# Rescheduling of the latent-value turns in the preparation phase, with Pool work reordered around the opening

A Trainium2 kernel in raw Bass, reviewed for correctness before it was run.

## The reference

~~~python
import numpy as np
import jax
import jax.numpy as jnp
def _softmax(x, axis=-1):
    return jax.nn.softmax(x, axis=axis)
def _gelu(x):
    return jax.nn.gelu(x, approximate=True)
def _silu(x):
    return jax.nn.silu(x)
def _sigmoid(x):
    return jax.nn.sigmoid(x)
def _layernorm(x, axis=-1, eps=1e-05):
    m = jnp.mean(x, axis=axis, keepdims=True)
    v = jnp.var(x, axis=axis, keepdims=True)
    return (x - m) / jnp.sqrt(v + eps)
def _scatter_add(tgt, idx, src, axis=0):
    return tgt.at[idx].add(src)
def _segment_sum(src, seg, n):
    return jax.ops.segment_sum(src, seg, n)
kernel_name = 'mk_decoder_preln_d1_seqx_r4_3ccc3a'
def setup_inputs(seed: int=0):
    np.random.seed(seed)
    _w = jnp.asarray
    def _rec_inputs():
        import jax
        import jax.numpy as jnp
        _rk = jax.random.key(seed)
        x = -7.109e-05 + 0.9999 * jax.random.normal(jax.random.fold_in(_rk, 1), (16, 128, 1024), jnp.float32)
        _lenS = 128 - jax.random.randint(jax.random.fold_in(_rk, 7), (16,), 0, max(1, 128 // 4) + 1, jnp.int32)
        _lenS2 = 128 - jax.random.randint(jax.random.fold_in(_rk, 8), (16,), 0, max(1, 128 // 4) + 1, jnp.int32)
        _ctx_4096P = jax.random.normal(jax.random.fold_in(_rk, 11), (16, 16, 1024), jnp.float32)
        _ctx_4096c = jax.random.dirichlet(jax.random.fold_in(_rk, 511), 0.3 * jnp.ones((16,), jnp.float32), (16, 128))
        _ctx_4096t = jnp.einsum('bsk,bkd->bsd', _ctx_4096c, _ctx_4096P)
        _ctx_4096t = _ctx_4096t * jax.lax.rsqrt(jnp.mean(jnp.square(_ctx_4096t)) + 1e-12) * 0.953939
        ctx_4096 = -0.00010331 + 0.999899 * (_ctx_4096t + 0.3 * jax.random.normal(jax.random.fold_in(_rk, 611), (16, 128, 1024), jnp.float32))
        return (x, ctx_4096)
    x, ctx_4096 = _rec_inputs()
    def _L0_attn_setup():
        import jax, jax.numpy as jnp
        import numpy as np
        B, S, D = (1, 512, 1024)
        H = 32
        QL = 384
        KVL = 128
        DN = 128
        DR = 64
        DV = 128
        BASE = 10000.0
        FACTOR = 40.0
        BFAST, BSLOW = (32.0, 1.0)
        OLD_CTX = 4096.0
        MSCALE = 1.0
        def _yarn_inv_freq():
            freqs = 1.0 / BASE ** (jnp.arange(0, DR, 2, dtype=jnp.float32) / DR)
            wavelengths = 2.0 * jnp.pi / freqs
            ramp = jnp.clip((wavelengths / OLD_CTX - BSLOW) / (BFAST - BSLOW), 0.0, 1.0)
            scale = 1.0 - ramp + ramp * FACTOR
            return (freqs / scale, MSCALE)
        def _apply_rope(x, inv_freq, mscale):
            seq = x.shape[-2]
            pos = jnp.arange(seq, dtype=jnp.float32)
            f = jnp.concatenate([pos[:, None] * inv_freq[None, :]] * 2, axis=-1)
            cos = jnp.cos(f) * mscale
            sin = jnp.sin(f) * mscale
            half = DR // 2
            x1, x2 = (x[..., :half], x[..., half:])
            c1, c2 = (cos[:, :half], cos[:, half:])
            s2 = sin[:, half:]
            return jnp.concatenate([x1 * c1 - x2 * s2, x1 * s2 + x2 * c2], axis=-1)
        key = jax.random.key(seed)
        ks = jax.random.split(key, 10)
        def glorot(k, shape):
            lim = np.sqrt(6.0 / (shape[0] + shape[1])).astype(np.float32)
            return jax.random.uniform(k, shape, jnp.float32, -lim, lim)
        return {'hidden_states': jax.random.normal(ks[0], (B, S, D), jnp.float32), 'w_q_down': glorot(ks[1], (D, QL)), 'w_q_up_nope': glorot(ks[2], (QL, H * DN)), 'w_q_up_rope': glorot(ks[3], (QL, H * DR)), 'w_kv_down': glorot(ks[4], (D, KVL)), 'w_k_rope': glorot(ks[5], (D, DR)), 'w_uk': glorot(ks[6], (H * DN, KVL)), 'w_uv': glorot(ks[7], (H * DV, KVL)), 'w_out': glorot(ks[8], (H * DV, D))}
    _L0_attn_all = _L0_attn_setup()
    _L0_attn_in = {k: v for k, v in _L0_attn_all.items() if k in ('w_q_down', 'w_q_up_nope', 'w_q_up_rope', 'w_kv_down', 'w_k_rope', 'w_uk', 'w_uv', 'w_out')}
    del _L0_attn_all
    def _L0_xattn_setup():
        import jax, jax.numpy as jnp
        import numpy as np
        key = jax.random.key(seed)
        k1, k2 = jax.random.split(key)
        B, Lq, Lk, D = (16, 256, 512, 1024)
        query = jax.random.normal(k1, (B, Lq, D), dtype=jnp.float32)
        key_t = jax.random.normal(k2, (B, Lk, D), dtype=jnp.float32)
        return {'query': query, 'key': key_t}
    _L0_xattn_all = _L0_xattn_setup()
    _L0_xattn_in = {k: v for k, v in _L0_xattn_all.items() if k in ()}
    del _L0_xattn_all
    def _L0_ffn_setup():
        import jax, jax.numpy as jnp
        import numpy as np
        import math
        D = 1024
        TOKENS = (4, 512)
        P = 0.8
        def conn_dense(kernel, x):
            w = jnp.where(kernel, jnp.asarray(1.0, x.dtype), jnp.asarray(-1.0, x.dtype))
            return x @ w
        def ei_dense(x, kernel, scale, p):
            in_dim = x.shape[-1]
            ne = round(in_dim * p)
            x_exc = x[..., :ne]
            x_inh = x[..., ne:]
            xx = jnp.concatenate([x_exc, -p / (1.0 - p) * x_inh], axis=-1)
            return scale * conn_dense(kernel, xx)
        key = jax.random.key(seed)
        ks = jax.random.split(key, 4)
        x = jax.random.normal(ks[0], (*TOKENS, D), dtype=jnp.float32)
        k0 = jax.random.bernoulli(ks[1], 0.5, (D, D))
        k1 = jax.random.bernoulli(ks[2], 0.5, (D, D))
        k2 = jax.random.bernoulli(ks[3], 0.5, (D, D))
        s = jnp.asarray(1.0 / math.sqrt(D), dtype=jnp.float32)
        return {'x': x, 'k0': k0, 's0': s, 'k1': k1, 's1': s, 'k2': k2, 's2': s}
    _L0_ffn_all = _L0_ffn_setup()
    _L0_ffn_in = {k: v for k, v in _L0_ffn_all.items() if k in ('k0', 's0', 'k1', 's1', 'k2', 's2')}
    del _L0_ffn_all
    return {'x': x, 'ctx_4096': ctx_4096, 'L0_attn_w_q_down': _L0_attn_in['w_q_down'], 'L0_attn_w_q_up_nope': _L0_attn_in['w_q_up_nope'], 'L0_attn_w_q_up_rope': _L0_attn_in['w_q_up_rope'], 'L0_attn_w_kv_down': _L0_attn_in['w_kv_down'], 'L0_attn_w_k_rope': _L0_attn_in['w_k_rope'], 'L0_attn_w_uk': _L0_attn_in['w_uk'], 'L0_attn_w_uv': _L0_attn_in['w_uv'], 'L0_attn_w_out': _L0_attn_in['w_out'], 'L0_ffn_k0': _L0_ffn_in['k0'], 'L0_ffn_s0': _L0_ffn_in['s0'], 'L0_ffn_k1': _L0_ffn_in['k1'], 'L0_ffn_s1': _L0_ffn_in['s1'], 'L0_ffn_k2': _L0_ffn_in['k2'], 'L0_ffn_s2': _L0_ffn_in['s2']}
def reference(x, ctx_4096, L0_attn_w_q_down, L0_attn_w_q_up_nope, L0_attn_w_q_up_rope, L0_attn_w_kv_down, L0_attn_w_k_rope, L0_attn_w_uk, L0_attn_w_uv, L0_attn_w_out, L0_ffn_k0, L0_ffn_s0, L0_ffn_k1, L0_ffn_s1, L0_ffn_k2, L0_ffn_s2):
    import jax
    import jax.numpy as jnp
    def _L0_attn_ref(hidden_states, w_q_down, w_q_up_nope, w_q_up_rope, w_kv_down, w_k_rope, w_uk, w_uv, w_out):
        import jax, jax.numpy as jnp
        import numpy as np
        B, S, D = (1, 512, 1024)
        H = 32
        QL = 384
        KVL = 128
        DN = 128
        DR = 64
        DV = 128
        BASE = 10000.0
        FACTOR = 40.0
        BFAST, BSLOW = (32.0, 1.0)
        OLD_CTX = 4096.0
        MSCALE = 1.0
        def _yarn_inv_freq():
            freqs = 1.0 / BASE ** (jnp.arange(0, DR, 2, dtype=jnp.float32) / DR)
            wavelengths = 2.0 * jnp.pi / freqs
            ramp = jnp.clip((wavelengths / OLD_CTX - BSLOW) / (BFAST - BSLOW), 0.0, 1.0)
            scale = 1.0 - ramp + ramp * FACTOR
            return (freqs / scale, MSCALE)
        def _apply_rope(x, inv_freq, mscale):
            seq = x.shape[-2]
            pos = jnp.arange(seq, dtype=jnp.float32)
            f = jnp.concatenate([pos[:, None] * inv_freq[None, :]] * 2, axis=-1)
            cos = jnp.cos(f) * mscale
            sin = jnp.sin(f) * mscale
            half = DR // 2
            x1, x2 = (x[..., :half], x[..., half:])
            c1, c2 = (cos[:, :half], cos[:, half:])
            s2 = sin[:, half:]
            return jnp.concatenate([x1 * c1 - x2 * s2, x1 * s2 + x2 * c2], axis=-1)
        b, s, _ = hidden_states.shape
        c_q = hidden_states @ w_q_down
        q_nope = (c_q @ w_q_up_nope).reshape(b, s, H, DN).transpose(0, 2, 1, 3)
        q_rope = (c_q @ w_q_up_rope).reshape(b, s, H, DR).transpose(0, 2, 1, 3)
        c_kv = hidden_states @ w_kv_down
        k_rope = (hidden_states @ w_k_rope)[:, None]
        inv_freq, mscale = _yarn_inv_freq()
        q_rope = _apply_rope(q_rope, inv_freq, mscale)
        k_rope = _apply_rope(k_rope, inv_freq, mscale)
        wuk = w_uk.reshape(H, DN, KVL)
        q_lat = jnp.einsum('bhsd,hdr->bhsr', q_nope, wuk)
        scores = jnp.einsum('bhsr,btr->bhst', q_lat, c_kv) + jnp.einsum('bhsd,btd->bhst', q_rope, k_rope[:, 0])
        scores = scores / jnp.sqrt(jnp.float32(DN + DR))
        causal = jnp.tril(jnp.ones((s, s), dtype=bool))
        scores = jnp.where(causal, scores, jnp.finfo(scores.dtype).min)
        probs = jax.nn.softmax(scores, axis=-1)
        out_lat = jnp.einsum('bhst,btr->bhsr', probs, c_kv)
        wuv = w_uv.reshape(H, DV, KVL)
        out = jnp.einsum('bhsr,hdr->bhsd', out_lat, wuv)
        out = out.transpose(0, 2, 1, 3).reshape(b, s, H * DV)
        return out @ w_out
    def _L0_xattn_ref(query, key):
        import jax, jax.numpy as jnp
        import numpy as np
        a = jnp.einsum('bqd,bkd->bqk', query, key)
        e = jax.nn.softmax(a, axis=-1)
        c = jnp.einsum('bqk,bkd->bqd', e, key)
        return c
    def _L0_ffn_ref(x, k0, s0, k1, s1, k2, s2):
        import jax, jax.numpy as jnp
        import numpy as np
        import math
        D = 1024
        TOKENS = (4, 512)
        P = 0.8
        def conn_dense(kernel, x):
            w = jnp.where(kernel, jnp.asarray(1.0, x.dtype), jnp.asarray(-1.0, x.dtype))
            return x @ w
        def ei_dense(x, kernel, scale, p):
            in_dim = x.shape[-1]
            ne = round(in_dim * p)
            x_exc = x[..., :ne]
            x_inh = x[..., ne:]
            xx = jnp.concatenate([x_exc, -p / (1.0 - p) * x_inh], axis=-1)
            return scale * conn_dense(kernel, xx)
        h = s0 * conn_dense(k0, x)
        h = jax.nn.relu(h) * 2.0
        h = ei_dense(h, k1, s1, P)
        h = jax.nn.relu(h) * 2.0
        return ei_dense(h, k2, s2, P)
    x = x + _L0_attn_ref(_layernorm(x, axis=-1), L0_attn_w_q_down, L0_attn_w_q_up_nope, L0_attn_w_q_up_rope, L0_attn_w_kv_down, L0_attn_w_k_rope, L0_attn_w_uk, L0_attn_w_uv, L0_attn_w_out)
    x = x + _L0_xattn_ref(_layernorm(x, axis=-1), ctx_4096)
    x = x + _L0_ffn_ref(_layernorm(x, axis=-1), L0_ffn_k0, L0_ffn_s0, L0_ffn_k1, L0_ffn_s1, L0_ffn_k2, L0_ffn_s2)
    return x
_drawn_inputs = setup_inputs
def setup_inputs(seed=0):
    import zlib
    import numpy as np
    out = dict(_drawn_inputs(seed))
    spreads = {}
    factors = {}
    for name, (base, spread) in spreads.items():
        noise = np.random.default_rng([zlib.crc32(name.encode()), seed]).standard_normal(out[name].shape)
        drawn = base * np.exp(spread * noise) if base else spread * noise
        out[name] = jnp.asarray(drawn.astype(out[name].dtype))
    for name, factor in factors.items():
        out[name] = (out[name] * factor).astype(out[name].dtype)
    return out
~~~

## The kernel before

This version passed the check below.

Parts that the change does not touch are left out, as marked.

~~~python
from contextlib import ExitStack
import numpy as np
import concourse.bass as bass
from concourse import mybir
F32 = mybir.dt.float32
F32R = mybir.dt.float32r
U8 = mybir.dt.uint8
I32 = mybir.dt.int32
ACT = mybir.ActivationFunctionType
ALU = mybir.AluOpType
AX_X = mybir.AxisListType.X
P = 128
BATCHES, SEQ, D = 16, 128, 1024
TOKENS = BATCHES * SEQ
KT = D // P
HEADS, QL, KVL, DN, DR, DV = 32, 384, 128, 128, 64, 128
QT = QL // P
HALF = DR // 2
QUAD = P // HALF
QUADS = HEADS // QUAD
PAIR = 2
CH = 512
CHUNKS = TOKENS // CH
BPC = CH // SEQ
GROUPS = 2
CPG = CHUNKS // GROUPS
BPG = BATCHES // GROUPS
EPS = 1e-5
SCORE_SCALE = float(1.0 / np.sqrt(np.float32(DN + DR)))
MASKED = -1e30
HEAD_W = QL + KVL + KVL + D
CQ_HI, CQ_LO = 0, QT * CH
KT_HI, KT_LO = 2 * QT * CH, 2 * QT * CH + CH
KV_HI, KV_LO = KT_LO + CH, KT_LO + 2 * CH
KR_HI, KR_LO = KT_LO + 3 * CH, KT_LO + 4 * CH
PACK = KR_LO + CH
def as_f32(ap):
    return ap.bitcast(F32)
def three_passes(pe, out, w_hi, w_lo, x_hi, x_lo, first, last):
    pe.matmul(out, w_hi, x_hi, start=first, stop=False)
    pe.matmul(out, w_hi, x_lo, start=False, stop=False)
    return pe.matmul(out, w_lo, x_hi, start=False, stop=last)
def decoder(nc, a, scratch, out_d):
    x, w_down, w_heads, w_rope, context, signs, consts = (
        a["x"], a["w_down"], a["w_heads"], a["w_rope"], a["context"], a["signs"], a)
    tok_d, wabs_d, wvo_d, wqr_d, parts_d, x1_d, x2_d = scratch
    STEPS, UNITS, ROPES = 8, 4, CPG
    LAYERS, HID = 3, 2 * KT
    COLUMNS, LAST_COLUMNS = ((0, CH), (CH, D)), ((0, CH), (CH, CH + CH // 2), (CH + CH // 2, D))
    PARTS = 2 * PAIR
    WC = 4 * P + DR
    SLICES = 3
    PIECES = (slice(0, 1), slice(1, 2), slice(2, 3), slice(3, 4), slice(4, 6), slice(6, KT))
    UK, ITEM_A, ITEM_B = QL, QL + KVL, DV + D
    ORDER = (2, 3, 0, 1)
    N = len(ORDER)
    ROPE_AT = {1: 0, 4: 1}
    SPREAD_AT, MEANS_BEHIND, RDEVS_BEHIND = (6, 6, 6, 5), (0, 0, 0, 2), (3, 3, 3, 4)
    VALUES_BEHIND = (None, 2, 2, 3)
    TWO_A_STEP = {0: 2, N - 1: 0}
    def in_step(i, k, late=0):
        k -= late
        if i in TWO_A_STEP:
            t = 2 * (k - TWO_A_STEP[i])
            return (t, t + 1) if 0 <= t < BPC else ()
        return (k - 1,) if 0 <= k - 1 < BPC else ()
    turns, highs = [], [("x", 0), ("x", 1)]
    for g in range(KT * N):
        if g + 2 < KT * N:
            highs.append(("x", g + 2))
        if g % KT == 2 and g > KT:
            turns.append(("kv", g // KT - 1))
            highs.append(("kv", g // KT - 1))
        if g % KT == SPREAD_AT[g // KT]:
            turns += [("m", g // KT), ("r", g // KT)]
            highs += [("m", g // KT), ("r", g // KT)]
    turns.append(("kv", N - 1))
    highs.append(("kv", N - 1))
    turn_at = {of: z for z, of in enumerate(turns)}
    hi_at = {of: z for z, of in enumerate(highs)}
    lows = [of for of in highs if of[0] in ("x", "kv")]
    swap = lows.index(("kv", N - 2))
    lows[swap:swap + 2] = lows[swap + 1], lows[swap]
    lo_at = {of: z for z, of in enumerate(lows)}
    BESIDE = {(1, 4): ("A", 0), (1, 6): ("A", 1), (2, 4): ("B", 0), (2, 6): ("B", 1),
              (3, 2): ("rope", 0), (3, 4): ("latent", 0), (3, 5): ("latent", 1)}
    WQR_W, WABS_W, WVO_W = QT * 2 * P, PAIR * QL, PAIR * D
    USES_PREPARED, USES_OPENING, USES_FULL, USES_SWITCH, USES_LATER = 8, 10, 24, 14, 12
    ctx = ExitStack()
    with ctx:
        TABLES, HOME, ALL = 0, 2688, 212832
        first_byte = 16512
        ctx.enter_context(nc.sbuf_tensor("arena", [P, ALL], U8))
# ... lines 94 to 172 left out
        def bank(name):
            return ctx.enter_context(nc.psum_tensor(name, [P, CH], F32))
        def sem(name):
            return ctx.enter_context(nc.semaphore(name))
        qbank = [bank(f"at_qbank{i}") for i in range(2)]
        score = ctx.enter_context(nc.psum_tensor("at_score", [P, PARTS, 2, SEQ], F32))
# ... lines 179 to 248 left out
        USE = {"full": [3 * s for s in range(STEPS)], "switch": [0, 3, 6, 7, 8, 11, 12, 13],
               "later": [0, 1, 4, 5, 6, 9, 10, 11], "last": [0, 1, 2, 3]}
        AFTER = {"full": 2, "switch": 2, "later": 0, "last": 0}
        ABSORB = {0: ("B", 3, 0, 0), 2: ("A", 0, 1, 1), 3: ("A", 2, 1, 2), 5: ("B", 0, 1, 3), 6: ("B", 1, 1, 4),
                  7: ("B", 2, 1, 5)}
        AHEAD, ITEMS = 5, 6
        CUT = {0: 0, 5: 1, 6: 2, 7: 3}
# ... lines 256 to 272 left out
        NORMS_IN_LAST = {0: 0, 1: 1, 2: 2, 5: 3, 6: 4}
        NORMS_IN_CROSS = {0: (5, 8), 1: (9,), 2: (6,), 3: (7,), 4: (10,), 5: (11,), 6: (12,), 7: (13,), 8: (14,), 9: (15,)}
        MOMENTS_IN_STEPS = {4: 0, 5: 1}
        HALVES_IN_WAITS, HALVES_BEHIND = {b: b - 5 if b < 11 else 7 for b in range(5, 12)}, {10: 6}
        NORMS = list(NORMS_IN_LAST.values()) + [n for b in range(BATCHES) for n in NORMS_IN_CROSS.get(b, ())]
        norm_at = {b: n for n, b in enumerate(NORMS)}
        FIRST_TILE = BATCHES - BPC
        LAST = GROUPS * QUADS - 1
        ALL_STEPS = STEPS * GROUPS * QUADS
# ... lines 282 to 291 left out
        block = ctx.enter_context(nc.Block())
        def quads(eng, slot, beside_last=None):
            for s in range(STEPS):
                slot(0, s, 2 * STEPS, "full", first_use(0))
# ... lines 296 to 303 left out
            for s in range(STEPS):
                slot(2 * QUADS - 1, s, STEPS, "last", first_use_later(2 * QUADS - 1))
                if beside_last is not None:
                    beside_last(s)
        def opens(m, s, step=0):
            return isinstance(m, int) and (m, s) == (0, step)
        def absorbed(kind, s):
            if kind == "full":
                return ABSORB.get(s)
            return ABSORB[s] if kind == "switch" and s == 0 else None
        def group_of(kind, s):
            return 1 if kind in ("later", "last") or (kind == "switch" and s >= STEPS) else 0
        @block.sync
        def _(sp):
# ... lines 318 to 371 left out
            def preparation():
# ... lines 373 to 398 left out
                def store_queries(i):
                    sp.wait_ge(tok_lo, 4 * i + QT)
                    sp.dma_start(tok_d[i][:, 0:KT_HI], as_f32(tok[:, i, 0:KT_HI])).then_inc(cq_out[i], 16)
                def store_keys(i):
# ... lines 403 to 618 left out
        def _(pe):
# ... lines 620 to 672 left out
            def absorb_pair(i, use, taken):
                for h in range(2):
                    if not (isinstance(taken, int) and taken + h <= 0):
                        pe.wait_ge(q_taken, taken + h)
                    at = h * ITEM_A
                    for k in range(QT):
                        ins = pe.matmul(qbank[(use + h) % 2][:, k * P:(k + 1) * P],
                                        ring[i][:, at + k * P:at + (k + 1) * P],
# ... lines 681 to 693 left out
            def latent(u, h, use, taken):
                pair, c = place(2 * u)
                pe.wait_ge(q_taken, taken)
                for k in range(QT):
                    cols = slice(h * QL + k * P, h * QL + (k + 1) * P)
                    ins = three_passes(pe, qbank[use % 2][:], wabs[pair][:, 0, cols], wabs[pair][:, 1, cols],
                                       tok[:, c, CQ_HI + k * CH:CQ_HI + (k + 1) * CH],
                                       tok[:, c, CQ_LO + k * CH:CQ_LO + (k + 1) * CH], k == 0, k == QT - 1)
                ins.then_inc(ql_mm, 1)
            def rope_half(c, half, use, taken):
                pe.wait_ge(q_taken, taken)
                for k in range(QT):
                    cols = slice((2 * k + half) * P, (2 * k + half + 1) * P)
                    ins = three_passes(pe, qbank[use % 2][:], wqr[:, 0, cols], wqr[:, 1, cols],
                                       tok[:, c, CQ_HI + k * CH:CQ_HI + (k + 1) * CH],
                                       tok[:, c, CQ_LO + k * CH:CQ_LO + (k + 1) * CH], k == 0, k == QT - 1)
                ins.then_inc(rope_mm, 1)
            def rope(c, use, taken):
                for half in range(2):
                    rope_half(c, half, use + half, taken + half)
            def scores(m, s, group, taken):
                pair, c = place(s)
                u = s // 2
                if not (isinstance(m, int) and STEPS * m + s == 0):
                    pe.wait_ge(score_taken, STEPS * m + s)
                pe.wait_ge(q_taken, taken)
                if s % UNITS == 0:
                    if group:
                        pe.wait_ge(key_in[c], 2 * 16)
                    pe.wait_ge(qrope_in[c], 64 * (m + s // STEPS + 1))
                if s == UNITS and not group:
                    pe.wait_ge(kr_lo, N)
                    pe.wait_ge(tok_lo, 4 * N)
# ... lines 727 to 748 left out
                    pe.wait_ge(prep_turn_taken, lo_at["kv", N - 1] + 1)
                pe.wait_ge(pT_lo_done, STEPS * m + s + 1)
                for bl in range(2):
                    cols = batch_cols(s, bl)
                    at = slice(bl * PAIR * SEQ, (bl + 1) * PAIR * SEQ)
                    ins = three_passes(pe, value[:, at], tok[:, c, KV_HI + cols.start:KV_HI + cols.stop],
                                       tok[:, c, KV_LO + cols.start:KV_LO + cols.stop],
                                       pT_hi[:, at], pT_lo[:, at], True, True)
                ins.then_inc(value_ready, 1)
            def output(m, s, bl):
                pair, _ = place(s)
                for n in range(2):
                    pe.wait_ge(added, 4 * (STEPS * m + s) + 2 * bl + n + 1)
                    for h in range(PAIR):
                        at = slice((bl * PAIR + h) * SEQ, (bl * PAIR + h + 1) * SEQ)
                        cols = slice(h * D + n * CH, h * D + (n + 1) * CH)
                        ins = three_passes(pe, outb[n][:], val_hi[s % 2][:, at], val_lo[s % 2][:, at],
                                           wvo[pair][:, 0, cols], wvo[pair][:, 1, cols],
                                           h == 0, h == PAIR - 1)
                    ins.then_inc(out_ready, 1)
            def preparation():
                pe.wait_ge(eps_set, 1)
                for n in (CH, CH, CH // 2):
                    pe.matmul(qbank[1][:, 0:n], kv_raw[:, 0:P], kv_raw[:, 0:n], start=True, stop=True)
                first = USES_PREPARED
                for i in range(N):
                    for k in range(KT if i < N - 1 else KT - 2):
                        for m in range(5):
                            project(i, m, k)
                            if i and (m, k) == (VALUES_BEHIND[i], 2):
                                turn_kv(i - 1)
                            if m == MEANS_BEHIND[i] and k == SPREAD_AT[i]:
                                spread_means(i)
                            if m == RDEVS_BEHIND[i] and k == SPREAD_AT[i]:
                                spread_rdevs(i)
                        if beside := BESIDE.get((i, k)):
                            what, n = beside
                            if what == "A":
                                pe.wait_ge(ring_in[n], 16)
                                absorb_pair(n, 2 * n, 2 * n - 1)
                            elif what == "B":
                                pe.wait_ge(ring_in[n], 32)
                                absorb_head(n, 4 + 2 * n, 3 + 2 * n)
                            elif what == "rope":
                                pe.wait_ge(wqr_lo, 1)
                                pe.wait_ge(tok_lo, 4 * (N - 2) + QT)
                                rope(0, first, first - 1)
                            else:
                                latent(n // 2, n % 2, first + 2 + n, first + 1 + n)
                for m in range(5):
                    for k in (KT - 2, KT - 1):
                        project(N - 1, m, k)
            def opening():
                first = USES_PREPARED
                pe.wait_ge(down_taken, taken(N - 1, 1))
                pe.wait_ge(tok_lo, 4 * (N - 1))
                pe.wait_ge(kr_lo, N - 1)
                scores(0, 0, 0, first + 4)
                latent(1, 0, first + 4, first + 3)
# ... lines 808 to 810 left out
                turn(0, 0)
                pe.wait_ge(tok_lo, 4 * (N - 1) + QT)
                rope_half(1, 0, first + 6, first + 5)
                rope_half(1, 1, first + 7, first + 6)
# ... lines 815 to 817 left out
                absorb_head(0, first + 8, first + 7)
            def slot(m, s, end, kind, first):
                use = USE[kind]
                if s + 1 < end:
                    turn(m, s + 1)
                if s + 2 < end:
                    t = s + 2
                    scores(m, t, group_of(kind, t), first - AFTER[kind] if t < 4 else first + use[2 * (t // 2) - 3] + 1)
# ... lines 826 to 831 left out
                u = s // 2 + 2
                if u < end // 2:
                    taken = use[s] - 1
                    if kind in ("switch", "later") and u >= UNITS and s % 2 == 0:
# ... lines 836 to 838 left out
                    latent(u, s % 2, use[s], first + taken)
                if s + 1 < end:
                    values(m, s + 1, group_of(kind, s + 1))
                else:
# ... lines 843 to 846 left out
                output(m, s, 1)
                if s in ROPE_AT and end > STEPS:
                    if kind == "full":
                        pe.wait_ge(wqr_lo, m + 2)
# ... lines 851 to 994 left out
        def _(act):
# ... lines 996 to 1034 left out
            def chunk_queries(i):
                if i >= CPG:
                    act.wait_ge(cq_out[i % CPG], 16)
                for m in range(QT):
                    query(i, m)
            def rope_keys(i):
                act.wait_ge(rot_ready, i + 1)
                act.activation(tok[0:DR, i % CPG, KR_HI:KR_HI + CH], rot_of(i)[:], ACT.Copy)
                act.activation(tok[DR:P, i % CPG, KR_HI:KR_HI + CH], rot_of(i)[:], ACT.Copy).then_inc(kr_hi, 1)
            def kv_values(i):
                act.wait_ge(prep_turn_ready, turn_at["kv", i] + 1)
                act.activation(tok[:, i % CPG, KV_HI:KV_HI + CH], prep_turned[:], ACT.Copy).then_inc(prep_turn_hi, 1)
# ... lines 1047 to 1064 left out
            def rope(m, c, moved):
                at = ROPES * m + c
                if moved is not None:
                    act.wait_ge(parts_out[1 - c], moved)
                for half in range(2):
# ... lines 1070 to 1083 left out
                act.activation(val_hi[s % 2][:], value[:], ACT.Copy).then_inc(val_hi_done, 1)
            def preparation():
                act.wait_ge(eps_set, 2)
                act.activation(std[:, 0:1], eps[:], ACT.Sqrt)
                cut_w_down(0)
                cut_x(0)
                cut_w_down(1)
                cut_x(1)
                cut_w_down(2)
                first = USES_PREPARED
                for i in range(N):
                    for k in range(KT):
                        s = KT * i + k + 2
                        if s < KT * N:
                            cut_x(s)
                        if (i, k) == (0, 0):
                            cut_w_down(3)
                        if (i, k) == (0, 1):
                            cut_w_down(4)
                        if (i, k) == (0, 2):
                            cut_w_down(5)
                        if (i, k) in ((0, 5), (0, 6)):
                            sum_weights(k - 5)
                        if k == 0 and i:
                            chunk_queries(i - 1)
                        if k == 3 and i:
                            rope_keys(i - 1)
                        if k == 2 and i:
                            keys(i - 1)
                            kv_values(i - 1)
                        if (i, k) == (N - 1, 0):
                            act.wait_ge(wqr_raw_in, 16)
                            act.activation(wqr[:, 0], wqr_raw, ACT.Copy).then_inc(wqr_hi, 1)
                        if (i, k) == (N - 1, 3):
                            rope(0, 0, None)
                        for t in in_step(i, k, 1 if i in TWO_A_STEP else 0):
                            root(i, t)
                        if k == SPREAD_AT[i]:
                            take_spread("m", i)
                            take_spread("r", i)
                        if (i, k) == (0, 6):
                            sum_weights(2)
                        if (i, k) == (0, 7):
                            sum_weights(3)
                            sum_weights(4)
                        if (i, k) == (N - 1, 5):
                            act.activation(std[:, 0:1], eps[:], ACT.Exp)
                        if beside := BESIDE.get((i, k)):
                            what, n = beside
                            if what == "A":
                                take_pair(n, 2 * n, 2 * n)
                            elif what == "B":
                                take_head(n, 4 + 2 * n, 4 + 2 * n)
                            elif what == "latent":
                                latent(0, n // 2, n % 2, first + 2 + n)
                chunk_queries(N - 1)
            def opening():
                first = USES_PREPARED
                keys(N - 1)
                exps(0, 0)
                latent(0, 1, 0, first + 4)
                latent(0, 1, 1, first + 5)
                turn(0, 0)
                exps(0, 1)
                kv_values(N - 1)
                values(0, 0)
                take_head(2, first + 8, 8)
                rope(0, 1, 16)
            def slot(m, s, end, kind, first):
                use = USE[kind]
                if s + 1 < end:
                    turn(m, s + 1)
                part = absorbed(kind, s)
# ... lines 1157 to 1159 left out
                if part and what == "B":
                    act.wait_ge(ring_in[i], 16 * (ITEMS // 2 * m + (AHEAD + at) // 2 + 1))
                    if opens(m, s):
                        act.wait_ge(tok_lo, 4 * N)
                    cut_half(0, i, count)
                if s + 2 < end:
                    exps(m, s + 2)
                if s // 2 + 2 < end // 2:
                    latent(m, s // 2 + 2, s % 2, use[s])
                if s + 1 < end:
                    values(m, s + 1)
                if opens(m, s, 1):
                    rope_keys(N - 1)
                if part and what == "B":
                    cut_half(1, i, count)
                if s - 1 in ROPE_AT and end > STEPS:
                    c = ROPE_AT[s - 1]
                    rope(m + 1, c, 16 * (m + 1 + c))
# ... lines 1178 to 1278 left out
        def _(pool):
            def cut_w_down(j):
# ... lines 1281 to 1284 left out
                pool.tensor_tensor(w_hi[:, rows, WC:5 * P], w_raw[:, rows, 4 * P:WC], as_f32(w_hi[:, rows, 4 * P:WC]),
                                   ALU.subtract).then_inc(w_lo_done, 1)
            def scale_outputs(i, which):
                pool.wait_ge(prep_turn_hi, hi_at["r", i] + 1)
                for m in which:
# ... lines 1290 to 1307 left out
            def cut_half(m, s, n, i):
                pool.wait_ge(w_hi_done, cuts_high(m, s, n))
                low = ring_low[i]
                if n == 0:
                    pool.tensor_tensor(low[:, 0:DV], ring[i][:, 0:DV], as_f32(uv_hi[:]), ALU.subtract)
                cols = slice(DV + n * CH, DV + (n + 1) * CH)
                pool.tensor_tensor(low[:, cols], ring[i][:, cols], as_f32(proj_hi[:]), ALU.subtract).then_inc(w_lo_done, 1)
            def cut_rope(m):
                pool.wait_ge(wqr_hi, m + 1)
                pool.tensor_tensor(wqr[:, 1], wqr_raw, as_f32(wqr[:, 0]), ALU.subtract).then_inc(wqr_lo, 1)
            def normalise(m, s):
                i = s % 2
                pool.wait_ge(rsum_ready, STEPS * m + s + 1)
                pool.tensor_tensor(probs[i][:], probs[i][:], rsum[i].unsqueeze(2).to_broadcast([P, PARTS, SEQ]),
                                   ALU.mult).then_inc(probs_ready, 1)
            def rope_sums(taken):
                pool.wait_ge(q_taken, taken)
                for half, op in ((0, ALU.subtract), (1, ALU.add)):
                    pool.tensor_tensor(rope_tmp[:, 2 * half, :], rope_tmp[:, 2 * half, :],
                                       rope_tmp[:, 2 * half + 1, :], op).then_inc(rope_sum, 1)
            def rope_low(m, c):
                at = ROPES * m + c
                for half in range(2):
                    pool.wait_ge(rope_hi, 2 * at + half + 1)
                    pool.tensor_tensor(rope_parts[:, 2 + half, :], rope_tmp[:, 2 * half, :],
                                       as_f32(rope_parts[:, half, :]), ALU.subtract).then_inc(rope_lo, 1)
            def opening():
                first = USES_PREPARED
                pool.wait_ge(w_lo_done, 2)
                for j in range(1, len(PIECES)):
                    cut_w_down(j)
                for i in range(N - 1):
                    scale_outputs(i, range(QT) if i == N - 2 else range(4))
                    for m in range(QT):
                        query(i, m)
                    if i == N - 2:
                        scale_outputs(i, (3,))
                        cut_rope(0)
                    scale_outputs(i, (4,))
                    rope_key_sum(i)
                    if i == N - 2:
                        pool.wait_ge(rope_lo, 2)
                    rope_keys_low(i)
                scale_outputs(N - 1, range(5))
                normalise(0, 0)
                normalise(0, 1)
                rope_sums(first + 8)
                rope_low(0, 1)
            def slot(m, s, end, kind, first):
                finish = s - 1 in ROPE_AT and end > STEPS
                part = absorbed(kind, s)
                heads = part is not None and part[0] == "B"
                if heads:
                    cut_half(m, s, 0, (AHEAD + part[3]) % 2)
                if finish:
                    rope_sums(first + USE[kind][s - 1] + 3)
                if heads:
                    cut_half(m, s, 1, (AHEAD + part[3]) % 2)
                if s + 2 < end:
                    normalise(m, s + 2)
                if opens(m, s, 1):
                    rope_key_sum(N - 1)
                    rope_keys_low(N - 1)
                if finish:
                    rope_low(m + 1, ROPE_AT[s - 1])
                if s == 0 and kind == "full":
                    cut_rope(m + 1)
            for c in range(CPG):
                ins = pool.memset(as_f32(tok[DR:P, c, KR_LO:KR_LO + CH]), 0.0)
            ins.then_inc(zeroed, 1)
            pool.wait_ge(zeroed, 1)
            def cross_root(b):
                pool.wait_ge(cr_var_done, norm_at[b] + 1)
                pool.tensor_tensor(cr_rstd[:, b:b + 1], cr_var[:, b:b + 1], power[:, 0:1],
                                   ALU.pow).then_inc(cr_rstd_done, 1)
                pool.wait_ge(cr_rstd_done, norm_at[b] + 1)
                pool.tensor_scalar(cr_shift[:, b:b + 1], cr_mv[:, b, 0:1], cr_rstd[:, b:b + 1], -1.0,
                                   ALU.mult, ALU.mult).then_inc(cr_shift_done, 1)
            def feed_root(c):
                pool.wait_ge(ff_var_done, c + 1)
                pool.tensor_tensor(ff_rstd[:], ff_var[:], power, ALU.pow).then_inc(ff_rstd_done, 1)
            def plain_signs(k):
                return pool.tensor_scalar(ff_w[0][:, k, :], ff_bits[0][:, k, :], 2.0, -1.0, ALU.mult, ALU.add)
            def cross():
                pool.wait_ge(bits_in[0], 16)
                pool.wait_ge(ql_mm, PAIR * (UNITS * LAST + UNITS))
                for k in (5, 6):
                    plain_signs(k)
                places = iter((7, 0, 1, 2, 3, 4))
                for b in NORMS[len(NORMS_IN_LAST):]:
                    cross_root(b)
                    k = next(places, None)
                    if k == 2:
                        pool.wait_ge(value_ready, ALL_STEPS)
                    if k is not None:
                        ins = plain_signs(k)
                    if k == 4:
# ... lines 1405 to 1429 left out
        def _(dve):
# ... lines 1431 to 1481 left out
            def keys(i):
                c = i % CPG
                dve.wait_ge(tok_lo, 4 * i + QT)
                dve.wait_ge(tok_hi, 4 * i + 4)
                dve.scalar_tensor_tensor(out=tok[:, c, KT_LO:KT_LO + CH], in0=kv_raw[:], scalar=SCORE_SCALE,
                                         in1=as_f32(tok[:, c, KT_HI:KT_HI + CH]), op0=ALU.mult,
                                         op1=ALU.subtract).then_inc(tok_lo, 1)
            def rope_keys(i, which=range(3)):
# ... lines 1490 to 1504 left out
                if 2 in which:
                    dve.tensor_tensor(by_batches(sin_of(i)[x2, :]), by_batches(of[x1, :]), table(sin, x1, HALF),
                                      ALU.mult).then_inc(k_sin_done, 1)
            def kv_values(i):
                c = i % CPG
                dve.wait_ge(prep_turn_hi, hi_at["kv", i] + 1)
# ... lines 1511 to 1536 left out
            def rope(m, c, use, used):
                if used is not None:
                    dve.wait_ge(rope_lo, used)
                for half in range(2):
# ... lines 1541 to 1577 left out
            def preparation():
                dve.memset(kv_raw[:], 0.0).then_inc(eps_set, 1)
                dve.memset(eps[:], EPS).then_inc(eps_set, 1)
                cut_first_weights()
                cut_x(0)
                cut_first_rope_weights()
                cut_x(1)
                first = USES_PREPARED
                for i in range(N):
                    for k in range(KT):
                        s = KT * i + k
                        if k == KT - 1 and i < N - 1:
                            centre_outputs(i, (0,) if i else range(5))
                        if s + 2 < KT * N and (i, k) != (N - 1, 3):
                            cut_x(s + 2)
                        for t in in_step(i, k):
                            if t == 0 and i:
                                dve.wait_ge(prep_turn_hi, hi_at["m", i - 1] + 1)
                            moments(i, t)
                        for t in in_step(i, k, 2 if i in TWO_A_STEP else 1):
                            if t == 0 and i:
                                dve.wait_ge(prep_turn_hi, hi_at["r", i - 1] + 1)
                            inverse(i, t)
                        if (i, k) == (N - 1, 2):
                            cut_x(s + 3)
                        if k == 2 and i:
                            if i == 1:
                                dve.wait_ge(const_in, 16 * 3)
                            keys(i - 1)
                            rope_keys(i - 1)
                            kv_values(i - 1)
                        if beside := BESIDE.get((i, k)):
                            what, n = beside
                            if what == "A":
                                take_pair(n, 2 * n, 2 * n)
                            elif what == "B":
                                take_head(n, 4 + 2 * n, 4 + 2 * n)
                            elif what == "rope":
                                rope(0, 0, first, None)
                                first_rope(first + 2)
                            else:
                                latent(0, n // 2, n % 2, first + 2 + n)
                        if k == KT - 1 and i:
                            centre_outputs(i, range(1, 5) if i < N - 1 else range(5))
            def opening():
                first = USES_PREPARED
                largest(0, 0)
                query(N - 1, 1)
                query(N - 1, 2)
                recip(0, 0)
                dve.wait_ge(scaled, 5 * N)
                latent(0, 1, 0, first + 4)
                latent(0, 1, 1, first + 5)
                largest(0, 1)
                turn(0, 0)
                rope_half(0, 1, 0, first + 6)
                recip(0, 1)
                rope_half(0, 1, 1, first + 7)
                values(0, 0)
                kv_values(N - 1)
                dve.wait_ge(val_lo_done, 1)
                dve.wait_ge(prep_turn_taken, lo_at["kv", N - 1] + 1)
                dve.sem_inc(added, 2)
                take_head(2, first + 8, 8)
                keys(N - 1)
            def slot(m, s, end, kind, first):
                use = USE[kind]
                g = group_of(kind, s)
                if s + 1 < end:
                    turn(m, s + 1)
                if s + 2 < end:
                    largest(m, s + 2)
                add(m, s, 0, 0, g)
                if opens(m, s):
                    rope_keys(N - 1, (0,))
                if opens(m, s, 1):
                    rope_keys(N - 1, (2,))
                if end == STEPS and s in MOMENTS_IN_STEPS:
                    cross_half_moments(3, MOMENTS_IN_STEPS[s])
                    if MOMENTS_IN_STEPS[s] == 1:
                        cross_whole_moments(3)
                if s + 2 < end:
                    recip(m, s + 2)
                add(m, s, 0, 1, g)
                if s // 2 + 2 < end // 2:
                    latent(m, s // 2 + 2, s % 2, use[s])
                if s + 1 < end:
                    values(m, s + 1)
                add(m, s, 1, 0, g)
                if opens(m, s):
                    rope_keys(N - 1, (1,))
                add(m, s, 1, 1, g)
                if s in ROPE_AT and end > STEPS:
                    c = ROPE_AT[s]
                    rope(m + 1, c, use[s] + 1, 2 * (ROPES * (m + 1) + c))
# ... lines 1673 to 1685 left out
            def cross_whole_moments(b):
# ... lines 1687 to 1689 left out
                dve.wait_ge(cr_mv_done, count)
                dve.tensor_scalar(cr_var[:, b:b + 1], cr_mv[:, b, 1:2], EPS, None, ALU.add).then_inc(cr_var_done, 1)
            def cross_moments(b):
                for h in range(2):
# ... lines 1694 to 1721 left out
            def feed_variances(c):
# ... lines 1723 to 1726 left out
                dve.wait_ge(ff_mv_done, c + 1)
                dve.tensor_scalar(ff_var[:], ff_mv[:, :, 1], EPS, None, ALU.add).then_inc(ff_var_done, 1)
            def feed_normalise(c, t):
                if t == 0:
# ... lines 1731 to 1742 left out
            def cross():
                for b in range(BATCHES):
# ... lines 1745 to 1758 left out
                    if b == 1:
                        dve.wait_ge(ff_const_in, 16 * 3)
                        dve.tensor_scalar(scale2[:, 0:LAYERS], scale[:, 0:LAYERS], 2.0, None, ALU.mult).then_inc(scale2_ready, 1)
                    if FIRST_TILE <= b < BATCHES - 1:
                        feed_normalise(0, b - FIRST_TILE + 1)
# ... lines 1764 to 1795 left out
            def beside_last(s):
                if s in NORMS_IN_LAST and s not in MOMENTS_IN_STEPS:
                    cross_moments(NORMS_IN_LAST[s])
            preparation()
# ... lines 1800 to 1803 left out
def build(nc, a, out):
    def scratch(name, shape):
        return nc.dram_tensor(name, shape, F32, kind="Internal").ap()
    decoder(nc, a, (scratch("tok_d", [CPG, P, PACK]), scratch("wabs_d", [QUADS, P, 2, 2 * PAIR * QL]),
                    scratch("wvo_d", [QUADS, P, 2, 2 * PAIR * D]), scratch("wqr_d", [QUADS, P, 2 * QT * 2 * P]),
                    scratch("parts_d", [CPG, P, 4, CH]), scratch("x1_d", [TOKENS // GROUPS, D]),
                    scratch("x2_d", [TOKENS, D])), out)
def constants():
# ... lines 1812 to 1815 left out
    inv = freqs / (np.float32(1.0) - ramp + ramp * np.float32(40.0))
    angle = (np.arange(SEQ, dtype=np.float32)[None, :] * inv[:, None]).astype(np.float32)
    cos, sin = np.cos(angle).astype(np.float32), np.sin(angle).astype(np.float32)
    root = np.float32(np.sqrt(SCORE_SCALE))
    row = np.arange(KT * P).reshape(KT, P).T
    inhibitory = row >= round(D * 0.8)
    return {
        "ident": np.eye(P, dtype=np.float32),
        "mask": np.where(np.tril(np.ones((SEQ, SEQ), bool)), 0, MASKED).astype(np.float32),
        "cos": np.tile(cos * root, (QUAD, 1)),
        "sin": np.tile(sin * root, (QUAD, 1)),
# ... lines 1827 to 1829 left out
def kernel(x, ctx_4096, L0_attn_w_q_down, L0_attn_w_q_up_nope, L0_attn_w_q_up_rope, L0_attn_w_kv_down,
# ... lines 1831 to 1843 left out
    heads = heads.reshape(QUADS, QUAD, P, HEAD_W).transpose(0, 2, 1, 3)
    w_rope = np.asarray(L0_attn_w_q_up_rope).reshape(QT, P, QUADS, QUAD, 2, HALF).transpose(2, 1, 0, 4, 3, 5)
    w_rope = w_rope.reshape(QUADS, P, QT, 2, P)
    ctx_t = ctx_4096.reshape(BATCHES, SEQ, KT, P).transpose(0, 3, 2, 1).reshape(BATCHES, P, KT * SEQ)
    context = np.concatenate([ctx_4096, ctx_t], axis=2)
# ... lines 1849 to 1856 left out
    a = {name: nc.dram_tensor(f"in_{name}", v.shape, mybir.dt.from_np(v.dtype), kind="ExternalInput").ap()
         for name, v in arrays.items()}
    out = nc.dram_tensor("out", [TOKENS, D], F32, kind="ExternalOutput").ap()
# ... lines 1860 to 1863 left out
~~~

## The change

The last preparation pass carries the key and value work of the third chunk, the first rope and two cuts of x close together. The change makes `VALUES_BEHIND` a (k, m) position, so that the turn of that chunk's values can sit one step later, behind the more urgent rope work, on PE, ACT and DVE alike. On Pool, the rope weights are cut before the fourth output is scaled, and the normalisation of score step 2 moves ahead of the second half of a weight cut in the first slot. The arithmetic is meant to stay the same.

~~~diff
--- before.py
+++ after.py
@@ -55,9 +55,9 @@
     ORDER = (2, 3, 0, 1)
     N = len(ORDER)
     ROPE_AT = {1: 0, 4: 1}
     SPREAD_AT, MEANS_BEHIND, RDEVS_BEHIND = (6, 6, 6, 5), (0, 0, 0, 2), (3, 3, 3, 4)
-    VALUES_BEHIND = (None, 2, 2, 3)
+    VALUES_BEHIND = (None, (2, 2), (2, 2), (3, 2))
     TWO_A_STEP = {0: 2, N - 1: 0}
     def in_step(i, k, late=0):
         k -= late
         if i in TWO_A_STEP:
@@ -774,9 +774,9 @@
                 for i in range(N):
                     for k in range(KT if i < N - 1 else KT - 2):
                         for m in range(5):
                             project(i, m, k)
-                            if i and (m, k) == (VALUES_BEHIND[i], 2):
+                            if i and (k, m) == VALUES_BEHIND[i]:
                                 turn_kv(i - 1)
                             if m == MEANS_BEHIND[i] and k == SPREAD_AT[i]:
                                 spread_means(i)
                             if m == RDEVS_BEHIND[i] and k == SPREAD_AT[i]:
@@ -1109,14 +1109,16 @@
                         if k == 3 and i:
                             rope_keys(i - 1)
                         if k == 2 and i:
                             keys(i - 1)
+                        if i and k == VALUES_BEHIND[i][0] < 3:
                             kv_values(i - 1)
                         if (i, k) == (N - 1, 0):
                             act.wait_ge(wqr_raw_in, 16)
                             act.activation(wqr[:, 0], wqr_raw, ACT.Copy).then_inc(wqr_hi, 1)
                         if (i, k) == (N - 1, 3):
                             rope(0, 0, None)
+                            kv_values(N - 2)
                         for t in in_step(i, k, 1 if i in TWO_A_STEP else 0):
                             root(i, t)
                         if k == SPREAD_AT[i]:
                             take_spread("m", i)
@@ -1336,14 +1338,14 @@
                 pool.wait_ge(w_lo_done, 2)
                 for j in range(1, len(PIECES)):
                     cut_w_down(j)
                 for i in range(N - 1):
-                    scale_outputs(i, range(QT) if i == N - 2 else range(4))
+                    scale_outputs(i, range(QT if i == N - 2 else 4))
                     for m in range(QT):
                         query(i, m)
                     if i == N - 2:
+                        cut_rope(0)
                         scale_outputs(i, (3,))
-                        cut_rope(0)
                     scale_outputs(i, (4,))
                     rope_key_sum(i)
                     if i == N - 2:
                         pool.wait_ge(rope_lo, 2)
@@ -1360,11 +1362,13 @@
                 if heads:
                     cut_half(m, s, 0, (AHEAD + part[3]) % 2)
                 if finish:
                     rope_sums(first + USE[kind][s - 1] + 3)
+                if opens(m, s):
+                    normalise(m, s + 2)
                 if heads:
                     cut_half(m, s, 1, (AHEAD + part[3]) % 2)
-                if s + 2 < end:
+                if s + 2 < end and not opens(m, s):
                     normalise(m, s + 2)
                 if opens(m, s, 1):
                     rope_key_sum(N - 1)
                     rope_keys_low(N - 1)
@@ -1604,8 +1608,9 @@
                             if i == 1:
                                 dve.wait_ge(const_in, 16 * 3)
                             keys(i - 1)
                             rope_keys(i - 1)
+                        if i and k == VALUES_BEHIND[i][0]:
                             kv_values(i - 1)
                         if beside := BESIDE.get((i, k)):
                             what, n = beside
                             if what == "A":
~~~

## The check

The check is the build for the chip, then a run in the instruction-level simulator with its race detector on. The run must end, and the outputs must be finite and agree with the reference within bounds. The ways it can end:

A. it passes
B. a data race: two accesses to the same memory (SBUF, PSUM or DRAM) that nothing orders, a PSUM bank conflict among them
C. a semaphore race: a wait that different increments can meet, or an increment or clear that is not ordered with a wait and can change what the wait sees
D. deadlock or hang: instructions wait on each other for ever, whether the build finds the cycle, the simulator stops, or the run times out
E. NaN or inf turns up in an output or on the way
F. wrong values: finite, but they differ from the reference by more than the check allows
G. a read of memory that was never written or still holds another tile's data, or an access out of bounds
H. the build refuses the kernel: no space, an operand or instruction that the hardware rules do not allow, or a check of the builder such as low-precision accumulation
I. the chip stops the program with an error

## The review, before the run

**Highest risk: the shared counter `prep_turn_hi`.** Its order is fixed by `highs`, and waits are looked up as `hi_at[...] + 1`. The list holds `x`, `kv`, `m` and `r` entries. ACT's `cut_x` is not shown, but it must increment this semaphore once per tile. Otherwise waits such as `hi_at["r", i] + 1` would exceed every increment and the earlier version could not have run.

The change leaves the generator alone. It still does `highs.append(("x", g + 2))` and, at `g % KT == 2`, `highs.append(("kv", g // KT - 1))`. At g = 26 and 27 this gives x28, kv2, x29.

The indices are as follows. Before kv2 there are 29 x entries (x0 to x28), kv0 and kv1, and three m/r pairs, which is 37. So `hi_at["kv", 2]` is 37 (wait for 38) and `hi_at["x", 29]` is 38 (wait for 39).

ACT's old order was (3,2): `cut_x(28)`, `kv_values(2)`; then (3,3): `cut_x(29)`. That matches the list. The new order is (3,2): `cut_x(28)`; then (3,3): `cut_x(29)`, `rope_keys(2)`, `rope(0, 0, None)`, `kv_values(N - 2)`. The count is 37 after x28, 38 after x29, and 39 only after kv2. The list and the engine now disagree.

**What DVE does with it.** At (3,2) it runs `cut_x(28)`, two `inverse` calls, then `if (i, k) == (N - 1, 2): cut_x(s + 3)`, which is x29. Only after that come `keys(2)`, `rope_keys(2)`, `rope(0, 0, first, None)` and `first_rope`.

DVE's `cut_x` is hidden. It needs ACT's high part, and the lookup table supplies `hi_at["x", 29] + 1 = 39`. So DVE waits for ACT's kv2.

ACT cannot get there. At (3,3), before kv2, it executes `act.wait_ge(rot_ready, i + 1)` for i = 2. That rotation comes from Pool's `rope_key_sum(2)`, which needs the products of DVE's `rope_keys(2)`. Those stand behind the blocked `cut_x(29)`. `rope(0, 0, None)` on ACT likewise needs DVE's rope products from the same step. DVE waits for ACT and ACT waits, through Pool, for DVE. The skill page "Debugging Trainium Hangs" lists an unsatisfiable set of semaphore waits as a usual kernel-level cause.

Even without the cycle, DVE's `kv_values(2)` would wait for 38. x29's cut now meets that value before ACT has written `KV_HI`. That wait lies behind the stuck wait in program order.

**Other counters.**
- `lows` is safe. Its swap gives x28, x29, kv2, and DVE still runs in that order, with x30 at (3,4).
- `turns` is safe. kv2 at k = 3 still falls after m2/r2 and before m3/r3 at `SPREAD_AT[3] = 5`.
- PE is safe for i = 1 and 2, since `(k, m) == (2, 2)` is the same place as before. For i = 3 it can reach the turn, because x27's low part is cut at DVE's (3,1).
- The `None` entry is guarded by `if i and`, so there is no bad index at i = 0.
- ACT's `k == VALUES_BEHIND[i][0] < 3` selects i = 1 and 2 only, so kv2 is cut once.

**Pool.**
- `cut_rope(0)` ahead of `scale_outputs(2, (3,))` waits for `wqr_hi`, which ACT raises at (3,0). ACT needs only the queries' scaled outputs before that, so no cycle arises.
- `normalise(0, 2)` before the second `cut_half` agrees with ACT, which runs `exps(m, s + 2)` before its own `cut_half(1, ...)`. The `not opens(m, s)` guard prevents a second call. The order of the Pool cuts is unchanged.

**Numerics, shapes, bounds.** No operand, slice, dtype or buffer changes. There is nothing new for the build to refuse, and no new uninitialised read ahead of the blocked wait.

The least trustworthy place is the unchanged `highs` list against ACT's new order at (3,3). The remaining doubt is the hidden body of DVE's `cut_x`. If it did not wait through `hi_at["x", s]`, the early wait in `kv_values(2)` would surface as a race.

Chances: A 6%, B 6%, C 3%, D 81%, E 1%, F 1%, G 1%, H 1%, I 0%.

Forecast: D

## The result

The version deadlocked.

~~~text
DeadlockException: Deadlock detected!
simulate(): machine quiescent with 47 timeline(s) still parked — deadlock:
  core 0 I-1358: parked on DeviceAcquire { device: Engine { engine: PE, component: WAIT_STAGE }, role: OTHER, parts: DeviceParts { mask: 65535, mode: 0 } }
  core 0 I-1358: parked on SemWait { wait: SyncWait { sync_type: semaphore, id: 161, ant_name: Some("at_q_taken"), wait_mode: sem_ge_imm, wait_value: Some(9), wait_reg: None }, receive_overhead_ns: 29 }
  core 0 I-1359: parked on DeviceAcquire { device: Engine { engine: PE, component: WAIT_STAGE }, role: OTHER, parts: DeviceParts { mask: 65535, mode: 0 } }
  core 0 I-1360: parked on DeviceAcquire { device: Engine { engine: PE, component: WAIT_STAGE }, role: OTHER, parts: DeviceParts { mask: 65535, mode: 0 } }
  core 0 I-1361: parked on DeviceAcquire { device: Engine { engine: PE, component: WAIT_STAGE }, role: OTHER, parts: DeviceParts { mask: 65535, mode: 0 } }
  core 0 I-1362: parked on DeviceAcquire { device: Engine { engine: PE, component: WAIT_STAGE }, role: OTHER, parts: DeviceParts { mask: 65535, mode: 0 } }
  core 0 I-1363: parked on DeviceAcquire { device: Engine { engine: PE, component: WAIT_STAGE }, role: OTHER, parts: DeviceParts { mask: 65535, mode: 0 } }
  core 0 I-1364: parked on DeviceAcquire { device: Engine { engine: PE, component: WAIT_STAGE }, role: OTHER, parts: DeviceParts { mask: 65535, mode: 0 } }
  core 0 I-1365: parked on DeviceAcquire { device: Engine { engine: PE, component: WAIT_STAGE }, role: OTHER, parts: DeviceParts { mask: 65535, mode: 0 } }
  core 0 I-1376: parked on Devic
~~~

## The repair

A later version passed the same check. Against the failing version:

~~~diff
--- before.py
+++ after.py
@@ -62,31 +62,29 @@
         k -= late
         if i in TWO_A_STEP:
             t = 2 * (k - TWO_A_STEP[i])
             return (t, t + 1) if 0 <= t < BPC else ()
         return (k - 1,) if 0 <= k - 1 < BPC else ()
     turns, highs = [], [("x", 0), ("x", 1)]
     for g in range(KT * N):
         if g + 2 < KT * N:
             highs.append(("x", g + 2))
-        if g % KT == 2 and g > KT:
+        if g >= KT and g % KT == VALUES_BEHIND[g // KT][0]:
             turns.append(("kv", g // KT - 1))
             highs.append(("kv", g // KT - 1))
         if g % KT == SPREAD_AT[g // KT]:
             turns += [("m", g // KT), ("r", g // KT)]
             highs += [("m", g // KT), ("r", g // KT)]
     turns.append(("kv", N - 1))
     highs.append(("kv", N - 1))
     turn_at = {of: z for z, of in enumerate(turns)}
     hi_at = {of: z for z, of in enumerate(highs)}
     lows = [of for of in highs if of[0] in ("x", "kv")]
-    swap = lows.index(("kv", N - 2))
-    lows[swap:swap + 2] = lows[swap + 1], lows[swap]
     lo_at = {of: z for z, of in enumerate(lows)}
     BESIDE = {(1, 4): ("A", 0), (1, 6): ("A", 1), (2, 4): ("B", 0), (2, 6): ("B", 1),
               (3, 2): ("rope", 0), (3, 4): ("latent", 0), (3, 5): ("latent", 1)}
     WQR_W, WABS_W, WVO_W = QT * 2 * P, PAIR * QL, PAIR * D
     USES_PREPARED, USES_OPENING, USES_FULL, USES_SWITCH, USES_LATER = 8, 10, 24, 14, 12
     ctx = ExitStack()
     with ctx:
         TABLES, HOME, ALL = 0, 2688, 212832
         first_byte = 16512
~~~

## Which parts matter

Each of these was run through the same check:

- only the part of the repair at lines 71 to 71 (from `if g % KT == 2 and g > KT:`) of the failing version: passed the check
- only the part of the repair at lines 82 to 83 (from `swap = lows.index(("kv", N - 2))`) of the failing version: deadlocked, as before

## Why

The change moved ACT's `kv_values(N - 2)` from step (3,2) to step (3,3), but left the generator that numbers the increments at `if g % KT == 2 and g > KT:`. That generator builds `highs`, from which `hi_at` gives the values waited for on `prep_turn_hi`.

**The numbers.** In `highs`, x0 to x28 are 29 entries. Adding kv0, kv1 and three m/r pairs makes 37. So `hi_at["kv", 2]` is 37 (wait for 38), and `hi_at["x", 29]` is 38 (wait for 39). ACT now runs in another order. At (3,3) it runs `cut_x(29)`, which makes 38, then `rope_keys(2)`, then `rope(0, 0, None)`, and only then `kv_values(N - 2)`, which makes 39.

**The circle, in code order.**
- DVE at (3,2) runs `cut_x(28)`, then `cut_x(s + 3)`, which is x29. `keys(2)`, `rope_keys(2)` and `rope(0, 0, first, None)` come after it. The cut of x29 waits for 39, so it waits for ACT's kv2.
- ACT at (3,3) reaches `act.wait_ge(rot_ready, i + 1)` inside `rope_keys(2)` before it reaches kv2. That rotation comes through Pool's `rope_key_sum(2)` from DVE's `rope_keys(2)`, which stands behind the blocked cut.

**The printed line.** PE is parked on `at_q_taken` at 9. With `first` = 8, the rope beside (3,2) waits for 7 and 8. The latent beside (3,4) waits for `first + 1 + n`, which is 9 for n = 0. It is about to reuse `qbank[0]`, last used by the first rope half, and the taker of that half is DVE's rope at (3,2). PE is therefore a victim. It had already passed its turn of kv2 at (3,3), so ACT was not waiting for PE to make that turn.

**The repair.** The line `if g >= KT and g % KT == VALUES_BEHIND[g // KT][0]:` puts kv2 at g = 27, after x29. Then x29 waits for 38, which ACT reaches at (3,3) before `rope_keys(2)`, and kv2 waits for 39. This is a cure. It also corrects the number in DVE's `kv_values(2)`, whose old wait for 38 matched the increment of x29's cut. That second wrong number could do no harm here, because DVE waits for 39 earlier, in the cut of x29.

The whole repair changes nothing else in the tables. `turn_at` is the same, since no other turn lies between g = 26 and g = 27. `lo_at` is also the same. The failing version reached x29 at 31, kv2 at 32 and x30 at 33 through the swap, and the repaired one reaches them without it. Only the two entries of `hi_at` trade places.

The part runs agree. The generator line alone passed, and deleting the swap alone deadlocked as before. The swap's deletion keeps `lo_at` in step with DVE: with the new line and the old swap, `lo_at` would put x30 at 32 and kv2 at 33, while DVE cuts kv2 before x30. That combination passed, and nothing shown says why the check found no fault in it.

The reordering on Pool and the new (k, m) test on PE stand unchanged in the passing version, so neither deadlocks by itself.

**Not settled.** The message is cut off before any line that names DVE, ACT or Pool. The bodies of `cut_x` on ACT and DVE and of `rope_key_sum` are left out. The wait of DVE's cut on `prep_turn_hi` is inferred from the tables and from the part runs.

## On a chip

The same wait would hang on a chip, because the circle is made of the kernel's own semaphore waits and each engine's program order, not of a rule of the checker. This rests on the code and on the Trainium skill's page "Debugging Trainium Hangs", which names an unsatisfiable set of semaphore waits among the causes of a hang; no chip run is shown.

## The review in hindsight

The review chose D and named the cause. The step that decided it was comparing the unchanged `highs` list with ACT's new order and putting numbers on both: "`hi_at["kv", 2]` is 37 (wait for 38) and `hi_at["x", 29]` is 38 (wait for 39)". It then saw that DVE cuts x29 a step early, at (3,2), ahead of the `rope_keys(2)` on which ACT's (3,3) depends.

It cleared `turns` and `lows` separately, and the repair bears this out, since neither table's values change. It also pointed to DVE's early `kv_values(2)` wait, and the repair corrects its number too.

It said openly that the body of DVE's `cut_x` was assumed. It did not follow the stall on to PE, where the printed line comes from: the latent beside (3,4) waits for a `q_taken` of 9, which DVE's blocked rope would supply. That would have tied the forecast to a visible wait, but the conclusion did not need it.

## What to carry to other kernels

When waits look their values up in a table of the order of increments, moving an instruction past another increment of the same counter on the incrementing engine must move its entry in the table as well. For each shared counter, write the table's order beside the engine's program order and compare them entry by entry around the move. One exchanged pair can do two harms: one wait comes too late and can close a circle, and the other can be met by the wrong increment. Check each derived table on its own, since one may still agree while its neighbour does not.
